# A change to a kernel

A Trainium2 kernel in raw Bass. Each change is traced through the code before it is run; then its result is given, and at the end why.

## The inputs

The reference program's inputs, by name, type and shape:

~~~text
x: float32 [4, 256, 256]
ctx_1024: float32 [4, 4096, 256]
L0_xattn_Wq1: float32 [256, 512]
L0_xattn_Wk1: float32 [256, 512]
L0_xattn_Wv1: float32 [256, 512]
L0_xattn_Wk2: float32 [256, 512]
L0_xattn_Wv2: float32 [256, 512]
L0_xattn_Wo: float32 [512, 256]
L0_xattn_bo: float32 [256]
L0_attn_ln_w: float32 [256]
L0_attn_ln_b: float32 [256]
L0_attn_r_w1: float32 [256, 128]
L0_attn_r_b1: float32 [128]
L0_attn_r_w2: float32 [128, 1]
L0_attn_r_b2: float32 [1]
L0_attn_Wq: float32 [256, 256]
L0_attn_bq: float32 [256]
L0_attn_Wk: float32 [256, 256]
L0_attn_bk: float32 [256]
L0_attn_Wv: float32 [256, 256]
L0_attn_bv: float32 [256]
L0_attn_Wo: float32 [256, 256]
L0_attn_bo: float32 [256]
L0_attn_in_w: float32 [256, 1024]
L0_attn_conv_w: float32 [512, 4]
L0_attn_conv_b: float32 [512]
L0_attn_xproj_w: float32 [512, 48]
L0_attn_dt_w: float32 [16, 512]
L0_attn_dt_b: float32 [512]
L0_attn_A_log: float32 [512, 16]
L0_attn_Dp: float32 [512]
L0_attn_out_w: float32 [512, 256]
L0_ffn_router_w: float32 [8, 256]
L0_ffn_w_gate: float32 [8, 512, 256]
L0_ffn_w_up: float32 [8, 512, 256]
L0_ffn_w_down: float32 [8, 256, 512]
~~~

## The kernel

This version passes the check below. Parts that the changes do not touch are left out, as marked.

~~~python
from contextlib import ExitStack
import numpy as np
import concourse.bass as bass
from concourse import mybir
F32 = mybir.dt.float32
F32R = mybir.dt.float32r
ALU = mybir.AluOpType
ACT = mybir.ActivationFunctionType
AX_X = mybir.AxisListType.X
P = 128
B, N1, D = 4, 256, 256
N2 = 4096
DC = D // P
QT = N1 // P
TT = B * QT
HEADS, HD = 8, 64
# ... lines 17 to 22 left out
AH, AHD = 16, 16
TOP = N1 // 4
NS = N1 - TOP
HC = P // AHD
RH = D // 2
DIN = 2 * D
CT = DIN // P
DS, DCONV = 16, 4
# ... lines 31 to 33 left out
CUBIC = 0.044715
# ... lines 35 to 53 left out
class Norm:
# ... lines 55 to 59 left out
        self.var = sb(f"{name}_var", [P, n])
# ... lines 61 to 68 left out
    def normalize(self, dve, calls, x, out):
# ... lines 70 to 77 left out
        dve.tensor_scalar(self.var[:, :], self.agg[:, :, 1], EPS, None, ALU.add).then_inc(done, 1)
# ... lines 79 to 92 left out
    def root(self, act, calls):
        act.wait_ge(self.done, calls * self.per_call + 2 * self.n + 1)
        act.activation(self.root_var[:, :], self.var[:, :], ACT.Sqrt).then_inc(self.root_done, 1)
    def tiles_done(self, calls, tiles):
        return calls * self.per_call + 2 * self.n + self.STEPS + tiles
def cross_attention(nc, x, ctxT, w, X1, ident, psum):
    wq, wk1, wk2, wv1, wv2, wo, bo = (w[n] for n in ("Wq1", "Wk1", "Wk2", "Wv1", "Wv2", "Wo", "bo"))
    ctx, sems = ExitStack(), []
    with ctx:
        def sb(name, shape, dt=F32):
            return ctx.enter_context(nc.sbuf_tensor(name, shape, dt))
        def sem(name):
            sems.append(ctx.enter_context(nc.semaphore(name)))
            return sems[-1]
        ones = sb("xa_ones", [P, P], F32R)
        ctx_hi = sb("xa_ctx_hi", [P, DC, N2], F32R)
        with nc.sbuf_tensor("xa_ctx_in", [P, DC, N2], F32) as ctx_in:
            pass
        ctx_lo = sb("xa_ctx_lo", [P, DC, N2], F32R)
        with nc.sbuf_tensor("xa_xl_T", [P, DC, B * N1], F32) as xl_T:
# ... lines 113 to 123 left out
        with nc.sbuf_tensor("xa_xl", [P, TT, D], F32) as xl:
# ... lines 125 to 177 left out
        S, M, KQ, O = psum[:, 0:4, :], psum[:, 4:6, :], psum[:, 6, :], psum[:, 7, :]
        half = (slice(0, HD), slice(HD, P))
# ... lines 180 to 212 left out
        def _(sp):
            sp.dma_start(X1[:, :, :], x.rearrange("b (t p) d -> p (b t) d", p=P)).then_inc(x_loaded, 16)
            sp.dma_start(bo_sb, bo.rearrange("(a d) -> a d", a=1).broadcast_to([P, D])).then_inc(x_loaded, 16)
            sp.dma_start(wo_sb[:, :, :], wo.rearrange("(c p) n -> p c n", p=P)).then_inc(x_loaded, 16)
# ... lines 217 to 253 left out
        def _(pool):
            pool.memset(ident[:, :], 0.0).then_inc(setup, 1)
            pool.memset(ones[:, :].bitcast(F32), 1.0).then_inc(setup, 1)
# ... lines 257 to 281 left out
            for t in range(TT):
                pool.tensor_tensor(X1[:, t, :], X1[:, t, :], bo_sb, ALU.add).then_inc(bias_added, 1)
# ... lines 284 to 293 left out
        def _(act):
# ... lines 295 to 325 left out
            def exponentials(u, j):
                n = u * HG + j
                if n >= RING:
                    act.wait_ge(pv_done, n - RING + 1)
                    act.wait_ge(summed, sums_done(n - RING))
                act.wait_ge(scores_ready, n + 1)
                nc.scalar.activation(probs[:, n % RING, :], S[:, 2 * (n % 2):2 * (n % 2) + 2, :].rearrange(
                    "p h q -> p (h q)"), ACT.Exp, scale=HD ** -0.5).then_inc(exp_done, 1)
# ... lines 334 to 371 left out
        def _(dve):
# ... lines 373 to 405 left out
            def add_probs(u, j):
                n = u * HG + j
                dve.wait_ge(exp_done, n + 1)
                if j == 1:
                    if u > 0:
                        dve.wait_ge(sums_ready, u)
                    dve.tensor_tensor(prob_sum[:, :], probs[:, (n - 1) % RING, :], probs[:, n % RING, :],
                                      ALU.add).then_inc(summed, 1)
                else:
                    dve.wait_ge(summed, sums_done(n) - 1)
                    dve.tensor_tensor(prob_sum[:, :], prob_sum[:, :], probs[:, n % RING, :],
                                      ALU.add).then_inc(summed, 1)
# ... lines 418 to 428 left out
            def add_output(b):
                dve.wait_ge(out_projected, b + 1)
                dve.tensor_tensor(X1[:, b * QT:(b + 1) * QT, :], KQ.rearrange("p (t d) -> p t d", t=QT),
                                  X1[:, b * QT:(b + 1) * QT, :], ALU.add).then_inc(x1_done, 1)
# ... lines 433 to 484 left out
        def _(pe):
# ... lines 486 to 532 left out
            def project_values(c, j, maxima):
                b, g = 2 * c // PAIRS, (j + 1) // 2
                kind = 0 if g == 0 else 1
                wv = [(wv_hi[:, kind, k, :], wv_lo[:, kind, k, :]) for k in range(DC)]
# ... lines 537 to 664 left out
            project_output(B - 1)
# ... lines 666 to 670 left out
def mixer(nc, w, X1, ident, psum):
    ctx = ExitStack()
    with ctx:
        def sb(name, shape, dt=F32):
            return ctx.enter_context(nc.sbuf_tensor(f"mx_{name}", shape, dt))
        def sem(name):
            return ctx.enter_context(nc.semaphore(f"mx_{name}"))
        NT = B * NS
        HT = NT // 2
        TH, HB, NH = TT // 2, B // 2, B * N1 // 2
        RINGS, DECAYS, LEAD = 5, 2, 2
        OWN = [s for s in range(DS) if s % 3 == 2]
        LOW = 64
        VD = AHD + 1
        def take(area, at, *dims):
# ... lines 686 to 692 stand in the diff
        b_rows = take(rows_area, 0, DS, NT)
        xs = take(rows_area, 0, TT, D)
        th = take(rows_area, 0, CT, NT)
        z = take(rows_area, 2048, 2, NH)
        inner = take(rows_area, 3072, 2, NH)
        score = take(rows_area, 4096, B * N1)
        ties = take(rows_area, 5120, TT, N1)
        xn = take(rows_area, 7168, TT, D)
        xn_T = take(rows_area, 9216, DC, B * N1)
        zt = take(rows_area, 11264, 2, 2 * NS)
        c_area = sb("c_area", [P, len(OWN) * NT])
        c_rows = take(c_area, 0, len(OWN), NT)
        e = take(c_area, 0, 2, AH, TOP)
        o = take(c_area, 2048, 2, AH, AHD)
        o_T = take(c_area, 2560, 2, DC, P)
        drive_area = sb("drive", [P, RINGS * NT])
        drive = [take(drive_area, i * NT, NT) for i in range(RINGS)]
        in_w = take(drive_area, 0, DC, 2 * DIN)
        wq = take(drive_area, 2048, DC, D)
        wk = take(drive_area, 2560, DC, D)
        wv = take(drive_area, 3072, DC, D)
        xc = sb("xc", [P, CT, NT])
        perm = take(xc[:, :, :].rearrange("p c n -> p (c n)"), 0, TT, N1)
        mixed = sb("mixed", [P, B, 2, D])
        xp = take(mixed[:, :, :, :].rearrange("p b a d -> p (b a d)"), 0, DC, B, N1)
        perm_T = sb("perm_T", [P, B, 2, N1])
        xi = sb("xi", [P, CT, B, NS + DCONV - 1])
# ... lines 720 to 725 stand in the diff
        lnw = sb("lnw", [P, D])
        lnb = sb("lnb", [P, D])
        rw1 = sb("rw1", [P, DC, RH])
        rb1 = sb("rb1", [P, 1])
        rb1_root = sb("rb1_root", [P, 1])
        rw2 = sb("rw2", [P, 1])
        rb2 = sb("rb2", [P, 1])
# ... lines 733 to 739 stand in the diff
        xproj_w = sb("xproj_w", [P, CT, RANK])
        dt_w = sb("dt_w", [DTR, DIN])
        dt_b = sb("dt_b", [P, CT])
        a_log = sb("a_log", [P, CT, DS])
        a_neg = sb("a_neg", [P, CT, DS])
        skip = sb("skip", [P, CT])
        out_w = sb("out_w", [P, CT, D])
        stats = sb("stats", [P, TT, 6])
        agg = sb("agg", [P, TT, 2])
        var = sb("var", [P, 2, TT])
# ... lines 750 to 764 left out
        ones = sb("ones", [P, P])
        before = sb("before", [P, P])
        earlier = sb("earlier", [P, QT, N1])
        columns = sb("columns", [P, N1])
        q_T = sb("q_T", [P, DC, B, TOP])
        k_T = sb("k_T", [P, DC, B, TOP])
        head_mask = sb("head_mask", [P, HC])
        k_heads = [sb(f"k_heads{i}", [P, DC, HC, TOP]) for i in range(2)]
        v2 = sb("v2", [P, B, AH // 2, 2, VD])
        top = sb("top", [P, 2, AH])
        rsum = sb("rsum", [P, 2, AH])
        probs_T = sb("probs_T", [P, 2, AH // 2, P])
        banks = [psum[:, i, :] for i in range(8)]
        decay = [psum[:, 4 + 2 * i:6 + 2 * i, :].rearrange("p a n -> p (a n)")[:, 0:NT] for i in range(DECAYS)]
        c_row = psum[:, 2:4, 0:HT]
        scratch = nc.dram_tensor("mx_scratch", (2 * DS, NT), F32, kind="Internal").ap()
        route_loaded = sem("route_loaded")
        in_loaded = sem("in_loaded")
        qkv_loaded = sem("qkv_loaded")
# ... lines 784 to 822 left out
        xp_stored = sem("xp_stored")
        perm_transposed = sem("perm_transposed")
        perm_T_stored = sem("perm_T_stored")
        inner_projected = sem("inner_projected")
# ... lines 827 to 832 stand in the diff
        conv_step = sem("conv_step")
        conv_done = sem("conv_done")
        conv_tanh = sem("conv_tanh")
        xc_done = sem("xc_done")
# ... lines 837 to 844 left out
        z_projected = sem("z_projected")
        z_tanh = sem("z_tanh")
        z_done = sem("z_done")
# ... lines 848 to 854 left out
        a_exp = sem("a_exp")
        a_ready = sem("a_ready")
        a_scored = sem("a_scored")
        top_done = sem("top_done")
        shifted = sem("shifted")
        exp_done = sem("exp_done")
        probs_transposed = sem("probs_transposed")
# ... lines 862 to 867 stand in the diff
        a_out = sem("a_out")
        attended = sem("attended")
        zeroed = sem("zeroed")
        c_spread = sem("c_spread")
# ... lines 872 to 887 left out
        def half(b):
            return slice((b % 2) * TOP, (b % 2 + 1) * TOP)
        def rest(b):
            return slice((1 - b % 2) * TOP, (2 - b % 2) * TOP)
        block = ctx.enter_context(nc.Block())
        @block.sync
        def _(sp):
            def row(v):
                return v.rearrange("(a d) -> a d", a=1).broadcast_to([P, v.shape[0]])
            chunks = "(c p) n -> p c n"
            sp.dma_start(lnw[:, :], row(w["ln_w"])).then_inc(route_loaded, 16)
            sp.dma_start(lnb[:, :], row(w["ln_b"])).then_inc(route_loaded, 16)
# ... lines 900 to 902 left out
            sp.dma_start(rb2[:, :], row(w["r_b2"])).then_inc(route_loaded, 16)
            sp.dma_start(in_w, w["in_w"].rearrange(chunks, p=P)).then_inc(in_loaded, 16)
            sp.dma_start(conv_w[:, :, :], w["conv_w"].rearrange("(c p) k -> p c k", p=P)).then_inc(conv_loaded, 16)
            sp.dma_start(conv_b[:, :], w["conv_b"]).then_inc(conv_loaded, 16)
            sp.dma_start(wq, w["Wq"].rearrange(chunks, p=P)).then_inc(qkv_loaded, 16)
            sp.dma_start(wk, w["Wk"].rearrange(chunks, p=P)).then_inc(qkv_loaded, 16)
# ... lines 909 to 915 stand in the diff
            sp.dma_start(a_log[:, :, :], w["A_log"].rearrange("(c p) k -> p c k", p=P)).then_inc(ss_loaded, 16)
            sp.dma_start(skip[:, :], w["Dp"]).then_inc(ss_loaded, 16)
            sp.dma_start(out_w[:, :, :], w["out_w"].rearrange("(c p) k -> p c k", p=P)).then_inc(ss_loaded, 16)
            sp.dma_start(wo[:, :, :], w["Wo"].rearrange(chunks, p=P)).then_inc(out_loaded, 16)
            sp.dma_start(bo[:, :], row(w["bo"])).then_inc(out_loaded, 16)
# ... lines 921 to 923 left out
            def load_b(i):
                lo, hi = GROUPS[i]
                sp.dma_start(b_rows[:, lo:hi, :].rearrange("p s n -> p (s n)"),
                             scratch[lo:hi, :].rearrange("(a s) n -> a (s n)", a=1).broadcast_to([P, (hi - lo) * NT])
# ... lines 928 to 931 left out
            sp.wait_ge(z_done, 2 * CT)
            load_b(3)
            sp.wait_ge(attended, B)
            for k, s in enumerate(OWN):
                sp.dma_start(c_rows[:, k, :], scratch[DS + s:DS + s + 1, :].broadcast_to([P, NT])
                             ).then_inc(c_loaded[k], 16)
        @block.gpsimd
        def _(pool):
            pool.memset(ones[:, :], 1.0).then_inc(consts, 1)
# ... lines 941 to 952 left out
            pool.affine_select(out=head_mask[:, :], in_=head_mask[:, :], compare_op=ALU.is_ge, fill=0.0,
                               base=0, pattern=[[-AHD, HC]], channel_multiplier=1).then_inc(masked, 1)
            pool.wait_ge(masked, 3)
            pool.affine_select(out=head_mask[:, :], in_=head_mask[:, :], compare_op=ALU.is_ge, fill=0.0,
                               base=AHD - 1, pattern=[[AHD, HC]], channel_multiplier=-1).then_inc(masked, 1)
            pool.memset(parts[:, :].bitcast(F32), 0.0).then_inc(blank, 1)
            pool.memset(pick[:, :].bitcast(F32), 0.0).then_inc(blank, 1)
# ... lines 960 to 965 stand in the diff
                if b >= 2:
                    pool.wait_ge(a_scored, b - 1)
                for c in range(DC):
                    pool.tensor_tensor(k_heads[b % 2][:, c, :, :],
                                       k_T[:, c, b, :].unsqueeze(1).broadcast_to([P, HC, TOP]),
                                       head_mask[:, :].unsqueeze(2).broadcast_to([P, HC, TOP]),
                                       ALU.mult).then_inc(k_heads_done, 1)
            for ct in range(CT):
                pool.wait_ge(delta_done, ct + 1)
                pool.tensor_tensor(dx[:, ct, :], delta[:, ct, :], xc[:, ct, :], ALU.mult).then_inc(dx_done, 1)
                if ct == 0:
                    pool.wait_ge(z_done, 2 * CT)
# ... lines 978 to 981 left out
            pool.wait_ge(dx_done, CT)
# ... lines 983 to 989 left out
            for n in range(CT * DS):
                s = n % DS
                if n + LEAD < CT * DS:
# ... lines 993 to 996 left out
                    pool.wait_ge(scanned, n + 1)
                    pool.tensor_tensor(drive[n % RINGS][:, :], drive[n % RINGS][:, :], c_rows[:, OWN.index(s), :],
                                       ALU.mult).then_inc(read_out_p, 1)
        @block.scalar
# ... lines 1001 to 1006 stand in the diff
                                     banks[t][:, 0:DC * P].rearrange("p (c q) -> p c q", c=DC),
                                     ACT.Copy).then_inc(xn_T_stored, 1)
            def store_z(h):
# ... lines 1010 to 1014 left out
                nc.scalar.activation(inner[:, h, :], banks[TH * h][:, :], ACT.Square, bias=rb1_root[:, 0:1],
                                     scale=CUBIC ** 0.5).then_inc(z_squared, 1)
            def gelu_tanh(h):
                act.wait_ge(gelu_in, h + 1)
                nc.scalar.activation(inner[:, h, :], inner[:, h, :], ACT.Tanh, scale=GELU).then_inc(tanh_done, 1)
            def add_normed(t):
                act.wait_ge(gain_ready, 2)
                act.wait_ge(scaled, t + 1)
                nc.scalar.activation(X1[:, t, :], X1[:, t, :], ACT.Identity, bias=shift[:, t:t + 1],
                                     scale=gain[:, t:t + 1]).then_inc(x1_added, 1)
# ... lines 1025 to 1038 left out
            def store_xi(n):
                ct, h = n // 2, n % 2
                act.wait_ge(inner_projected, n + 1)
                nc.scalar.activation(xi[:, ct, HB * h:HB * (h + 1), DCONV - 1:],
                                     banks[n % 2][:, 0:HT].rearrange("p (b t) -> p b t", b=HB),
                                     ACT.Copy).then_inc(xi_stored, 1)
            def conv_tanhs(ct):
                act.wait_ge(conv_done, ct + 1)
                nc.scalar.activation(th[:, ct, :], xc[:, ct, :], ACT.Tanh).then_inc(conv_tanh, 1)
            def store_qk(c):
                act.wait_ge(qkv_loaded, 16 * QKV)
                act.wait_ge(qk_projected, 2 * c + 1)
                nc.scalar.activation(q_T[:, c, :, :], banks[4 + 2 * c][:, 0:B * TOP].rearrange("p (b q) -> p b q", b=B),
                                     ACT.Identity, bias=bq[:, c:c + 1]).then_inc(qk_stored, 1)
                act.wait_ge(qk_projected, 2 * c + 2)
                nc.scalar.activation(k_T[:, c, :, :], banks[5 + 2 * c][:, 0:B * TOP].rearrange("p (b q) -> p b q", b=B),
                                     ACT.Identity, bias=bk[:, c:c + 1]).then_inc(qk_stored, 1)
            def store_v(b):
                act.wait_ge(values_ready, 2)
                act.wait_ge(v_projected, b + 1)
                for h in range(2):
# ... lines 1060 to 1091 stand in the diff
                                     ACT.Copy).then_inc(proj_stored, 1)
            def bias_steps(ct):
                for h in range(2):
                    act.wait_ge(dt_projected, 2 * ct + h + 1)
                    nc.scalar.activation(delta[:, ct, h * HT:(h + 1) * HT], banks[h][:, 0:HT], ACT.Identity,
                                         bias=dt_b[:, ct:ct + 1]).then_inc(dt_biased, 1)
            def exp_steps(ct):
                act.wait_ge(dt_abs, ct + 1)
                nc.scalar.activation(dx[:, ct, :], dx[:, ct, :], ACT.Exp, scale=-1.0).then_inc(dt_exp, 1)
            def ln_steps(ct):
                act.wait_ge(dt_exp, ct + 1)
                nc.scalar.activation(dx[:, ct, :], dx[:, ct, :], ACT.Ln, bias=1.0).then_inc(dt_ln, 1)
            def exponentials(i):
                act.wait_ge(shifted, i + 1)
                nc.scalar.activation(e[:, i, :, :], e[:, i, :, :], ACT.Exp, scale=AHD ** -0.5).then_inc(exp_done, 1)
            def store_probs_T(i):
# ... lines 1108 to 1153 stand in the diff
        @block.vector
        def _(dve):
            def normalize_tile(t):
                dve.wait_ge(scaled, t + 1)
                dve.scalar_tensor_tensor(xn[:, t, :], xs[:, t, :], rstd[:, 1, t:t + 1], lnb[:, :],
                                         ALU.mult, ALU.add).then_inc(xn_ready, 1)
# ... lines 1160 to 1165 left out
            dve.tensor_scalar(var[:, 0, :], agg[:, :, 1], EPS, None, ALU.add).then_inc(normed, 1)
            dve.tensor_scalar(var[:, 1, :], agg[:, :, 1], 1.0 + EPS, EPS * EPS, ALU.mult, ALU.add).then_inc(normed, 1)
            dve.wait_ge(route_loaded, 16 * ROUTE)
            dve.wait_ge(consts, 6)
            for h in range(2):
                dve.memset(v2[h * TOP:(h + 1) * TOP, :, :, h, AHD:VD], 1.0).then_inc(values_ready, 1)
            dve.tensor_scalar(rw2_bc[:, :], ones[:, :], rw2[:, 0:1], None, ALU.mult).then_inc(rw2_ready, 1)
            dve.tensor_scalar(rb1_root[:, :], rb1[:, :], CUBIC ** 0.5, None, ALU.mult).then_inc(bias_scaled, 1)
            for t in range(TT):
                dve.scalar_tensor_tensor(xs[:, t, :], X1[:, t, :], agg[:, t, 0:1], lnw[:, :],
                                         ALU.subtract, ALU.mult).then_inc(scaled, 1)
                if t == TH - 1:
# ... lines 1178 to 1182 left out
                    dve.scalar_tensor_tensor(factor[:, :, :], square[:, :, :], -0.5, var[:, :, :], ALU.mult,
                                             ALU.mult).then_inc(normed, 1)
                    dve.wait_ge(normed, 2 * TT + 5)
                    dve.scalar_tensor_tensor(rstd[:, :, :], factor[:, :, :], 1.5, guess[:, :, :], ALU.add,
# ... lines 1187 to 1192 left out
            dve.tensor_scalar(gain[:, :], rstd[:, 0, :], 1.0, None, ALU.add).then_inc(gain_ready, 1)
            dve.scalar_tensor_tensor(shift[:, :], agg[:, :, 0], -1.0, rstd[:, 0, :], ALU.mult,
                                     ALU.mult).then_inc(gain_ready, 1)
            def gelu_inner(h):
                dve.wait_ge(z_squared, h + 1)
                dve.wait_ge(z_stored, h + 1)
                dve.scalar_tensor_tensor(inner[:, h, :], inner[:, h, :], 1.0, z[:, h, :], ALU.add,
# ... lines 1200 to 1204 left out
            def store_scores(h):
                dve.wait_ge(scored, h + 1)
                dve.tensor_scalar(score[:, h * NH:(h + 1) * NH], banks[TH * h + 1][:, :], 0.5, rb2[:, 0:1],
                                  ALU.mult, ALU.add).then_inc(score_stored, 1)
            def rank_tokens(h):
# ... lines 1210 to 1221 left out
                for t in tiles:
                    all_scores = score[:, (t // QT) * N1:(t // QT + 1) * N1]
                    dve.wait_ge(ties_done, t + 1)
                    dve.scalar_tensor_tensor(ties[:, t, :], all_scores, score_col[:, t:t + 1],
                                             ties[:, t, :], ALU.is_gt, ALU.add).then_inc(above_done, 1)
                dve.wait_ge(above_done, TH * (h + 1))
                dve.tensor_reduce(rank[:, at], ties[:, at, :], AX_X, ALU.add).then_inc(rank_done, 1)
                dve.wait_ge(rank_done, h + 1)
                dve.tensor_scalar(other[:, at], rank[:, at], float(TOP), None, ALU.is_ge).then_inc(other_done, 1)
                dve.tensor_scalar(base[:, at], rank[:, at], float(NS), None, ALU.add).then_inc(base_done, 1)
            def place_tokens(h):
# ... lines 1233 to 1242 left out
                dve.tensor_tensor(place[:, at], diff2[:, at], base[:, at], ALU.add).then_inc(placed, 1)
# ... lines 1244 to 1248 left out
            def store_xp(b):
                dve.wait_ge(permuted, b + 1)
                dve.tensor_copy(xp[:, :, b, :], banks[(0, 1, 4, 5)[b]][:, :].rearrange("p (c q) -> p c q", c=DC)
                                ).then_inc(xp_stored, 1)
# ... lines 1253 to 1267 left out
            for at in (0, LOW):
                dve.tensor_copy(pick[at:at + RANK, :], ident[0:RANK, 0:RANK]).then_inc(pick_ready, 1)
            def convolve(ct):
                dve.wait_ge(xi_stored, 2 * ct + 2)
                out = xc[:, ct, :].rearrange("p (b t) -> p b t", b=B)
                dve.tensor_scalar(out, xi[:, ct, :, 0:NS], conv_w[:, ct, 0:1], conv_b[:, ct:ct + 1],
                                  ALU.mult, ALU.add).then_inc(conv_step, 1)
                for j in range(1, DCONV):
                    dve.wait_ge(conv_step, (DCONV - 1) * ct + j)
                    dve.scalar_tensor_tensor(out, xi[:, ct, :, j:j + NS], conv_w[:, ct, j:j + 1], out,
                                             ALU.mult, ALU.add).then_inc(
                                                 conv_step if j < DCONV - 1 else conv_done, 1)
            def gate_inputs(ct):
                dve.wait_ge(conv_tanh, ct + 1)
                dve.scalar_tensor_tensor(xc[:, ct, :], th[:, ct, :], 1.0, xc[:, ct, :], ALU.add,
                                         ALU.mult).then_inc(xc_done, 1)
            dve.wait_ge(conv_halved, 2)
            dve.wait_ge(perm_transposed, B)
# ... lines 1286 to 1293 left out
            def attend(i):
# ... lines 1295 to 1299 left out
                for c in range(DC):
                    last = dve.tensor_tensor(e[:, i, c * HC:(c + 1) * HC, :], s[c],
                                             top[:, i, c * HC:(c + 1) * HC].unsqueeze(2).broadcast_to([P, HC, TOP]),
                                             ALU.subtract)
                last.then_inc(shifted, 1)
            def gate(m):
                dve.wait_ge(z_tanh, m + 1)
                dve.scalar_tensor_tensor(
                    z_gate[:, m // 2, HB * (m % 2):HB * (m % 2 + 1), :],
                    zt[:, m % 2, :].rearrange("p (b t) -> p b t", b=HB), 1.0,
                    banks[4 + m % 2][:, 0:HT].rearrange("p (b t) -> p b t", b=HB),
                    ALU.add, ALU.mult).then_inc(z_done, 1)
            def size_steps(ct):
                dve.wait_ge(dt_biased, 2 * ct + 2)
                dve.scalar_tensor_tensor(dx[:, ct, :], delta[:, ct, :], -1.0, delta[:, ct, :], ALU.mult,
                                         ALU.max).then_inc(dt_abs, 1)
            def finish_steps(ct):
                dve.wait_ge(dt_ln, ct + 1)
# ... lines 1318 to 1368 stand in the diff
                    at = slice(h * HT, (h + 1) * HT)
                    dve.scalar_tensor_tensor(xc[:, ct, at], xc[:, ct, at], skip[:, ct:ct + 1],
                                             banks[h][:, 0:HT], ALU.mult, ALU.add).then_inc(skipped, 1)
                dve.wait_ge(skipped, 2 * ct + 2)
# ... lines 1373 to 1375 left out
            for n in range(CT * DS):
# ... lines 1377 to 1379 left out
                dve.tensor_tensor_scan(drive[n % RINGS][:, :], decay[n % DECAYS], drive[n % RINGS][:, :], 0.0,
                                       ALU.mult, ALU.add).then_inc(scanned, 1)
# ... lines 1382 to 1389 left out
            finish(CT - 1)
            for b in range(B):
                dve.wait_ge(out_projected, 2 * b + 1)
                dve.tensor_copy(mixed[:, b, 0, :], banks[4 + 2 * (b % 2)][:, 0:D]).then_inc(mixed_done, 1)
                dve.wait_ge(out_projected, 2 * b + 2)
                dve.tensor_copy(mixed[rest(b), b, 1, :], banks[5 + 2 * (b % 2)][rest(b), 0:D]).then_inc(mixed_done, 1)
            for t in range(TT):
                dve.wait_ge(scattered, t + 1)
                dve.tensor_tensor(X1[:, t, :], X1[:, t, :], banks[t % 4][:, 0:D], ALU.add).then_inc(added, 1)
        @block.tensor
        def _(pe):
            def turn_tile(t):
                pe.wait_ge(xn_ready, t + 1)
                for c in range(DC):
                    i = pe.transpose(banks[t][:, c * P:(c + 1) * P], xn[:, t, c * P:(c + 1) * P], ident[:, :])
# ... lines 1405 to 1467 left out
            def project_inner(n, xi_first):
                ct, h = n // 2, n % 2
                for d in range(DC):
                    i = pe.matmul(banks[xi_first + n % 2][:, 0:HT],
                                  in_w[:, d, (ct if xi_first == 0 else CT + ct) * P:
                                       (ct + 1 if xi_first == 0 else CT + ct + 1) * P],
                                  xp[:, d, HB * h:HB * (h + 1), 0:NS], start=(d == 0), stop=(d == DC - 1))
                return i
            def project_inputs(n):
                pe.wait_ge(xp_stored, HB * (n % 2 + 1))
# ... lines 1478 to 1480 left out
            def project_gates(m):
                if m < 2:
                    pe.wait_ge(qk_stored, 2)
                else:
                    pe.wait_ge(z_done, m - 1)
                project_inner(m, 4).then_inc(z_projected, 1)
            def project_qk(c):
                for k, (bank, weights) in enumerate(((4 + 2 * c, wq), (5 + 2 * c, wk))):
                    for d in range(DC):
                        i = pe.matmul(banks[bank][:, 0:B * TOP], weights[:, d, c * P:(c + 1) * P],
                                      xp[:, d, :, NS:N1], start=(d == 0), stop=(d == DC - 1))
                    i.then_inc(qk_projected, 1)
# ... lines 1493 to 1503 stand in the diff
                for h in range(2):
                    i = pe.matmul(banks[h][0:RANK, 0:HT], xproj_w[:, ct, :], xc[:, ct, h * HT:(h + 1) * HT],
                                  start=(ct == 0), stop=(ct == CT - 1))
                if ct == CT - 1:
                    i.then_inc(projected, 1)
            def project_steps(ct):
                pe.wait_ge(proj_stored, 2)
                for h in range(2):
                    if ct > 0:
                        pe.wait_ge(dt_biased, 2 * ct - 1 + h)
                    pe.matmul(banks[h][:, 0:HT], dt_w[:, ct * P:(ct + 1) * P],
                              proj[0:DTR, h * HT:(h + 1) * HT], start=True, stop=True).then_inc(dt_projected, 1)
            def score_heads(b):
                first = 2 if b < 2 else 0
                pe.wait_ge(k_heads_done, DC * (b + 1))
                if b < 2:
                    pe.wait_ge(v_stored, 2 * B)
                else:
                    pe.wait_ge(dt_biased, 2 * CT)
                for c in range(DC):
                    i = pe.matmul(banks[first + c][half(b), :], q_T[:, c, b, :],
                                  k_heads[b % 2][:, c, :, :].rearrange("p h k -> p (h k)"),
                                  start=True, stop=True)
                i.then_inc(a_scored, 1)
            def turn_probs(i):
# ... lines 1529 to 1546 stand in the diff
            def turn_heads(i):
# ... lines 1548 to 1560 stand in the diff
            project_inputs(0)
            permute(2)
            permute(3)
            turn_permutation(2)
            turn_permutation(3)
            for n in range(1, 2 * CT):
                project_inputs(n)
            pe.wait_ge(qkv_loaded, 16 * QKV)
            pe.wait_ge(perm_T_stored, B)
            project_qk(0)
            project_qk(1)
            pe.wait_ge(ss_loaded, 16 * SSM)
            pe.wait_ge(xi_stored, 2 * CT)
# ... lines 1574 to 1595 stand in the diff
            turn_probs(0)
# ... lines 1597 to 1607 stand in the diff
            pe.wait_ge(proj_split, 1)
            def spread_row(s):
                r = DTR + DS + s
                for h in range(2):
                    i = pe.matmul(banks[2 + h][:, 0:HT], pick[:, r:r + 1].broadcast_to([P, P]),
                                  parts[:, h * HT:(h + 1) * HT], start=True, stop=True)
                i.then_inc(c_spread, 1)
            spread_row(0)
            for n in range(CT * DS):
# ... lines 1617 to 1619 left out
                else:
                    pe.wait_ge(read_out_v, n - pool_reads(n) + 1)
                    following = n + 2 if (n + 1) % DS in OWN else n + 1
                    if following < CT * DS:
# ... lines 1624 to 1626 left out
                for h in range(2):
                    i = pe.matmul(banks[h][:, 0:HT], ident[:, :], drive[n % RINGS][:, h * HT:(h + 1) * HT],
                                  start=(s == 0), stop=(s == DS - 1))
                i.then_inc(summed, 1)
            pe.wait_ge(gated, CT)
            for b in range(B):
                for a in range(2):
# ... lines 1634 to 1636 left out
                    n = P if a == 0 else NS - P
                    for ct in range(CT):
                        i = pe.matmul(banks[4 + 2 * (b % 2) + a][m, 0:D],
                                      xc[:, ct, b * NS + a * P:b * NS + a * P + n], out_w[:, ct, :],
                                      start=(ct == 0), stop=(ct == CT - 1))
                    i.then_inc(out_projected, 1)
            for t in range(TT):
# ... lines 1644 to 1647 left out
                for a in range(2):
                    i = pe.matmul(banks[t % 4][:, 0:D], perm_T[:, b, a, (t % QT) * P:(t % QT + 1) * P],
                                  mixed[:, b, a, :], start=(a == 0), stop=(a == 1))
                i.then_inc(scattered, 1)
def experts(nc, w, X1, out, ident, banks):
    ctx = ExitStack()
    with ctx:
        def sb(name, shape, dt=F32):
            return ctx.enter_context(nc.sbuf_tensor(f"ex_{name}", shape, dt))
        def sem(name):
            return ctx.enter_context(nc.semaphore(f"ex_{name}"))
# ... lines 1659 to 1707 left out
        down_done = [sem(f"down_done{half}") for half in range(2)]
# ... lines 1709 to 1715 left out
        def _(sp):
# ... lines 1717 to 1733 left out
            for half in range(2):
                tiles = slice(half * TH, (half + 1) * TH)
                sp.wait_ge(added, (E - 1) * TT + (half + 1) * TH + OPEN)
# ... lines 1737 to 1739 left out
        def _(pool):
# ... lines 1741 to 1752 left out
            def low_parts(e, half):
                pool.wait_ge(down_done[half], e * TH + OPEN)
# ... lines 1755 to 1777 left out
        def _(act):
# ... lines 1779 to 1798 left out
            def expert(e, k, up_next, down_next):
                for n in range(GU):
                    half, c = n // HC2, n % HC2
# ... lines 1802 to 1804 left out
                    nc.scalar.activation(tanh[:, n % 2, :], banks[2 * (n % 2)][:, :], ACT.Tanh,
                                         scale=0.5).then_inc(tanh_done, 1)
                    if c == 0:
                        act.wait_ge(down_done[half], e * TH + OPEN)
# ... lines 1809 to 1821 left out
        def _(dve):
# ... lines 1823 to 1846 left out
            dve.tensor_tensor(same[:, :, :, :], same[:, :, :, :],
                              less[:, :, :].unsqueeze(1).broadcast_to([P, TT, E, E]), ALU.mult).then_inc(step, 1)
            dve.wait_ge(step, 5)
            dve.tensor_tensor(above[:, :, :, :], above[:, :, :, :], same[:, :, :, :], ALU.add).then_inc(step, 1)
            dve.wait_ge(step, 6)
            dve.tensor_reduce(rank[:, :, :], above[:, :, :, :], AX_X, ALU.add).then_inc(step, 1)
# ... lines 1853 to 1857 left out
            dve.tensor_reduce(csum[:, :], chosen[:, :, :], AX_X, ALU.add).then_inc(step, 1)
# ... lines 1859 to 1865 left out
            def pieces(e, half):
                for c in range(HC2):
# ... lines 1868 to 1870 left out
                    dve.scalar_tensor_tensor(gated[:, n % 2, :], tanh[:, n % 2, :], 1.0, banks[b][:, :],
                                             ALU.add, ALU.mult).then_inc(gated_done, 1)
# ... lines 1873 to 1876 left out
            def add(e, half):
                for t in range(half * TT // 2, (half + 1) * TT // 2):
                    dve.wait_ge(down_done[half], e * TH + t % TH + 1 + OPEN)
                    dve.scalar_tensor_tensor(X1[:, t, :], banks[4 + t % 4][:, 0:D],
                                             combine[:, t, bass.ds(e, 1)], X1[:, t, :],
                                             ALU.mult, ALU.add).then_inc(added, 1)
# ... lines 1883 to 1892 left out
        def _(pe):
# ... lines 1894 to 1922 left out
            def down(k, e, half):
                for t in range(half * TT // 2, (half + 1) * TT // 2):
                    if t == half * TT // 2:
                        pe.wait_ge(h_split, e * GU + (half + 1) * HC2 + BUFFERS)
# ... lines 1927 to 1938 left out
                    i.then_inc(down_done[half], 1)
# ... lines 1940 to 1955 left out
def program(nc, x, ctxT, xattn, attn, ffn, out):
    ctx = ExitStack()
    with ctx:
        X1 = ctx.enter_context(nc.sbuf_tensor("X1", [P, TT, D], F32))
        ident = ctx.enter_context(nc.sbuf_tensor("ident", [P, P], F32))
        psum = ctx.enter_context(nc.psum_tensor("psum", [P, 8, 512], F32))
        banks = [psum[:, i, :] for i in range(8)]
# ... lines 1963 to 1993 left out
~~~

## The check

Each version is built for the chip and then run in the instruction-level simulator with its race detector on. The run must end, and the outputs must be finite and agree with the reference within bounds. A version can fail by a data race, a semaphore race, a deadlock, NaN or inf, wrong values, a read of memory that it has not written, or a refusal by the build. The simulator fills memory that was never written with NaN and refuses most reads of bytes that still belong to an earlier tile.

## Change 1, to the kernel above

~~~diff
--- before.py
+++ after.py
@@ -686,7 +686,7 @@
             n = 1
             for d in dims:
                 n *= d
-            names = "abcd"[:len(dims)]
+            names = "abcde"[:len(dims)]
             return area[:, at:at + n].rearrange(f"p ({' '.join(names)}) -> p {' '.join(names)}",
                                                 **dict(zip(names, dims)))
         rows_area = sb("rows", [P, DS * NT])
@@ -720,6 +720,7 @@
         dx = take(xi[:, :, :, :].rearrange("p c b t -> p (c b t)"), 0, CT, NT)
         z_gate = sb("z_gate", [P, CT, B, NS])
         delta = sb("delta", [P, CT, NT])
+        xa = take(delta[:, :, :].rearrange("p c n -> p (c n)"), 2 * NT, DC, B, 2, TOP)
         proj = sb("proj", [RANK, NT])
         parts = sb("parts", [P, NT], F32R)
         pick = sb("pick", [P, RANK], F32R)
@@ -733,7 +734,8 @@
         wo = sb("wo", [P, DC, D])
         bq = sb("bq", [P, DC])
         bk = sb("bk", [P, DC])
-        bv = sb("bv", [1, D])
+        bv = sb("bv", [P, D])
+        warm = sb("warm", [P, 1])
         bo = sb("bo", [P, D])
         conv_w = sb("conv_w", [P, CT, DCONV])
         conv_b = sb("conv_b", [P, CT])
@@ -827,6 +829,7 @@
         xi_stored = sem("xi_stored")
         qk_projected = sem("qk_projected")
         qk_stored = sem("qk_stored")
+        xa_stored = sem("xa_stored")
         k_heads_done = sem("k_heads_done")
         v_projected = sem("v_projected")
         v_stored = sem("v_stored")
@@ -862,6 +865,7 @@
         probs_T_stored = sem("probs_T_stored")
         o_ready = sem("o_ready")
         rsum_done = sem("rsum_done")
+        o_scaled = sem("o_scaled")
         o_stored = sem("o_stored")
         o_transposed = sem("o_transposed")
         o_T_stored = sem("o_T_stored")
@@ -909,7 +913,7 @@
             sp.dma_start(wv, w["Wv"].rearrange(chunks, p=P)).then_inc(qkv_loaded, 16)
             sp.dma_start(bq[:, :], w["bq"]).then_inc(qkv_loaded, 16)
             sp.dma_start(bk[:, :], w["bk"]).then_inc(qkv_loaded, 16)
-            sp.dma_start(bv[:, :], w["bv"].rearrange("(a d) -> a d", a=1)).then_inc(qkv_loaded, 16)
+            sp.dma_start(bv[:, :], row(w["bv"])).then_inc(qkv_loaded, 16)
             sp.dma_start(xproj_w[:, :, :], w["xproj_w"].rearrange("(c p) k -> p c k", p=P)).then_inc(ss_loaded, 16)
             sp.dma_start(dt_w[:, :], w["dt_w"]).then_inc(ss_loaded, 16)
             sp.dma_start(dt_b[:, :], w["dt_b"]).then_inc(ss_loaded, 16)
@@ -960,6 +964,10 @@
             pool.wait_ge(conv_loaded, 32)
             pool.tensor_scalar(conv_w[:, :, :], conv_w[:, :, :], 0.5, None, ALU.mult).then_inc(conv_halved, 1)
             pool.tensor_scalar(conv_b[:, :], conv_b[:, :], 0.5, None, ALU.mult).then_inc(conv_halved, 1)
+            for b in range(B):
+                pool.wait_ge(xp_stored, b + 1)
+                for twice in range(2):
+                    pool.tensor_copy(xa[:, :, b, twice, :], xp[:, :, b, NS:N1]).then_inc(xa_stored, 1)
             pool.wait_ge(masked, 4)
             pool.wait_ge(qk_stored, 2 * DC)
             for b in range(B):
@@ -1001,6 +1009,7 @@
         def _(act):
             act.wait_ge(normed, 2 * TT + 2)
             nc.scalar.activation(root_var[:, :, :], var[:, :, :], ACT.Sqrt).then_inc(root_done, 1)
+            nc.scalar.activation(warm[:, :], var[:, 0, 0:1], ACT.Tanh)
             def store_xn_T(t):
                 act.wait_ge(xn_transposed, t + 1)
                 nc.scalar.activation(xn_T[:, :, t * P:(t + 1) * P],
@@ -1060,32 +1069,33 @@
                     at = slice(h * TOP, (h + 1) * TOP)
                     nc.scalar.activation(v2[at, b, :, h, 0:AHD], banks[2 + b % 2][at, 0:D].rearrange(
                         "p (a h e) -> p a h e", a=AH // 2, h=2)[:, :, h, :], ACT.Copy).then_inc(v_stored, 1)
+            def z_tanhs(m):
+                act.wait_ge(z_projected, m + 1)
+                if m >= 2:
+                    act.wait_ge(z_done, m - 1)
+                nc.scalar.activation(zt[:, m % 2, :], banks[4 + m % 2][:, 0:HT], ACT.Tanh, scale=0.5).then_inc(z_tanh, 1)
             for b in range(HB):
                 store_perm_T(b)
             store_xi(0)
             for b in range(HB, B):
                 store_perm_T(b)
-            for n in range(1, 2 * CT - 1):
+            for n in range(1, 5):
                 store_xi(n)
             conv_tanhs(0)
-            store_xi(2 * CT - 1)
+            for n in range(5, 2 * CT):
+                store_xi(n)
+            conv_tanhs(1)
             store_qk(0)
-            conv_tanhs(1)
             store_qk(1)
             store_v(0)
+            conv_tanhs(2)
             store_v(1)
+            store_v(2)
+            store_v(3)
             act.wait_ge(ss_loaded, 16 * SSM)
             nc.scalar.activation(a_neg[:, :, :], a_log[:, :, :], ACT.Exp).then_inc(a_exp, 1)
-            conv_tanhs(2)
-            store_v(2)
-            store_v(3)
-            def z_tanhs(m):
-                act.wait_ge(z_projected, m + 1)
-                if m >= 2:
-                    act.wait_ge(z_done, m - 1)
-                nc.scalar.activation(zt[:, m % 2, :], banks[4 + m % 2][:, 0:HT], ACT.Tanh, scale=0.5).then_inc(z_tanh, 1)
+            conv_tanhs(3)
             z_tanhs(0)
-            conv_tanhs(3)
             act.wait_ge(projected, 1)
             for h in range(2):
                 nc.scalar.activation(proj[:, h * HT:(h + 1) * HT], banks[h][0:RANK, 0:HT],
@@ -1108,46 +1118,47 @@
                 for n in range(2):
                     act.wait_ge(probs_transposed, 2 * i + n + 1)
                     nc.scalar.activation(probs_T[:, i, 4 * n:4 * n + 4, :],
-                                         banks[6 + n][:, :].rearrange("p (a q) -> p a q", a=4),
+                                         banks[(6, 0)[i] + n][:, :].rearrange("p (a q) -> p a q", a=4),
                                          ACT.Copy).then_inc(probs_T_stored, 1)
             def store_o_T(i):
                 act.wait_ge(o_transposed, i + 1)
-                nc.scalar.activation(o_T[:, i, :, :], banks[7][:, 0:DC * P].rearrange(
+                nc.scalar.activation(o_T[:, i, :, :], banks[(7, 1)[i]][:, 0:DC * P].rearrange(
                     "p (c q) -> p c q", c=DC), ACT.Copy).then_inc(o_T_stored, 1)
+            exponentials(0)
             z_tanhs(1)
             bias_steps(0)
-            exponentials(0)
+            z_tanhs(2)
             bias_steps(1)
-            z_tanhs(2)
-            bias_steps(2)
             exp_steps(0)
             z_tanhs(3)
-            bias_steps(3)
+            bias_steps(2)
             exp_steps(1)
             z_tanhs(4)
+            bias_steps(3)
             exp_steps(2)
-            store_probs_T(0)
-            exp_steps(3)
-            z_tanhs(5)
-            exponentials(1)
-            z_tanhs(6)
             act.wait_ge(blank, 2)
             nc.scalar.activation(parts[0:RANK, :], proj[:, :], ACT.Copy).then_inc(proj_hi_done, 1)
+            exp_steps(3)
+            store_probs_T(0)
+            exponentials(1)
+            z_tanhs(5)
+            for ct in range(CT):
+                ln_steps(ct)
+            store_probs_T(1)
+            z_tanhs(6)
             store_o_T(0)
             z_tanhs(7)
-            store_probs_T(1)
-            for ct in range(CT):
-                ln_steps(ct)
             store_o_T(1)
             act.wait_ge(a_ready, 1)
             act.wait_ge(delta_done, 1)
-            act.wait_ge(zeroed, 1)
             for n in range(CT * DS):
                 ct, s = n // DS, n % DS
                 if s == 0 and ct > 0:
                     act.wait_ge(delta_done, ct + 1)
                 if n >= DECAYS:
                     act.wait_ge(scanned, n - DECAYS + 1)
+                else:
+                    act.wait_ge(zeroed, n + 1)
                 nc.scalar.activation(decay[n % DECAYS].rearrange("p (b t) -> p b t", b=B)[:, :, 1:NS],
                                      delta[:, ct, :].rearrange("p (b t) -> p b t", b=B)[:, :, 1:NS], ACT.Exp,
                                      scale=a_neg[:, ct, s:s + 1]).then_inc(decay_done, 1)
@@ -1318,51 +1329,56 @@
                 dve.scalar_tensor_tensor(delta[:, ct, :], delta[:, ct, :], 0.0, dx[:, ct, :],
                                          ALU.max, ALU.add).then_inc(delta_done, 1)
             def normalize_heads(i):
-                heads = banks[6][:, 0:AH * VD].rearrange("p (h e) -> p h e", h=AH)
+                heads = banks[(6, 0)[i]][:, 0:AH * VD].rearrange("p (h e) -> p h e", h=AH)
                 dve.wait_ge(o_ready, i + 1)
                 dve.reciprocal(rsum[:, i, :], heads[:, :, AHD]).then_inc(rsum_done, 1)
                 dve.wait_ge(rsum_done, i + 1)
                 dve.tensor_tensor(o[:, i, :, :], heads[:, :, 0:AHD],
-                                  rsum[:, i, :].unsqueeze(2).broadcast_to([P, AH, AHD]), ALU.mult).then_inc(o_stored, 1)
+                                  rsum[:, i, :].unsqueeze(2).broadcast_to([P, AH, AHD]), ALU.mult).then_inc(o_scaled, 1)
+                dve.wait_ge(o_scaled, i + 1)
+                flat = o[:, i, :, :].rearrange("p h e -> p (h e)")
+                dve.tensor_tensor(flat, flat, bv[:, :], ALU.add).then_inc(o_stored, 1)
             def add_attended(i):
                 dve.wait_ge(a_out, i + 1)
                 dve.wait_ge(out_loaded, 32)
                 if i == 0:
                     dve.wait_ge(z_projected, 2 * CT)
                 for b in range(2 * i, 2 * i + 2):
-                    dve.tensor_tensor(mixed[half(b), b, 1, :], banks[7][half(b), 0:D], bo[half(b), :],
+                    dve.tensor_tensor(mixed[half(b), b, 1, :], banks[(7, 1)[i]][half(b), 0:D], bo[half(b), :],
                                       ALU.add).then_inc(attended, 1)
+            def zero_starts(i):
+                dve.memset(decay[i].rearrange("p (b t) -> p b t", b=B)[:, :, 0:1], 0.0).then_inc(zeroed, 1)
             attend(0)
             gate(0)
+            dve.wait_ge(a_exp, 1)
+            dve.tensor_scalar(a_neg[:, :, :], a_neg[:, :, :], -1.0, None, ALU.mult).then_inc(a_ready, 1)
+            gate(1)
             size_steps(0)
-            gate(1)
+            gate(2)
             size_steps(1)
-            gate(2)
+            gate(3)
             size_steps(2)
-            gate(3)
+            gate(4)
             size_steps(3)
             attend(1)
-            gate(4)
-            gate(5)
-            normalize_heads(0)
-            dve.wait_ge(a_exp, 1)
-            dve.tensor_scalar(a_neg[:, :, :], a_neg[:, :, :], -1.0, None, ALU.mult).then_inc(a_ready, 1)
-            gate(6)
             dve.wait_ge(proj_hi_done, 1)
             dve.tensor_tensor(parts[LOW:LOW + RANK, :], proj[:, :], parts[0:RANK, :].bitcast(F32),
                               ALU.subtract).then_inc(proj_split, 1)
-            gate(7)
-            add_attended(0)
+            gate(5)
+            normalize_heads(0)
             finish_steps(0)
-            normalize_heads(1)
             finish_steps(1)
             finish_steps(2)
             finish_steps(3)
+            gate(6)
+            normalize_heads(1)
+            add_attended(0)
+            dve.wait_ge(attended, 2)
+            zero_starts(1)
+            gate(7)
+            dve.wait_ge(z_done, 2 * CT)
+            zero_starts(0)
             add_attended(1)
-            dve.wait_ge(attended, B)
-            for i in range(DECAYS):
-                last = dve.memset(decay[i].rearrange("p (b t) -> p b t", b=B)[:, :, 0:1], 0.0)
-            last.then_inc(zeroed, 1)
             def finish(ct):
                 dve.wait_ge(summed, DS * (ct + 1))
                 for h in range(2):
@@ -1493,11 +1509,11 @@
             def project_values(b):
                 if b >= 2:
                     pe.wait_ge(v_stored, 2 * (b - 1))
-                for h in range(2):
-                    out = banks[2 + b % 2][h * TOP:(h + 1) * TOP, 0:D]
-                    for d in range(DC):
-                        pe.matmul(out, xp[:, d, b, NS:N1], wv[:, d, :], start=(d == 0), stop=False)
-                    i = pe.matmul(out, ones[0:1, 0:TOP], bv[:, :], start=False, stop=True)
+                if b == 0:
+                    pe.wait_ge(xa_stored, 2 * B)
+                for d in range(DC):
+                    i = pe.matmul(banks[2 + b % 2][:, 0:D], xa[:, d, b, :, :].rearrange("p a q -> p (a q)"),
+                                  wv[:, d, :], start=(d == 0), stop=(d == DC - 1))
                 i.then_inc(v_projected, 1)
             def project_states(ct):
                 pe.wait_ge(xc_done, ct + 1)
@@ -1529,18 +1545,16 @@
                 pe.wait_ge(exp_done, i + 1)
                 flat = e[:, i, :, :].rearrange("p h k -> p (h k)")
                 for n in range(2):
-                    if i == 1:
-                        pe.wait_ge((o_stored, attended)[n], (1, 2)[n])
                     for a in range(4):
                         pair = 4 * n + a
-                        last = pe.transpose(banks[6 + n][:, a * P:(a + 1) * P],
+                        last = pe.transpose(banks[(6, 0)[i] + n][:, a * P:(a + 1) * P],
                                             flat[:, pair * P:(pair + 1) * P], ident[:, :])
                     last.then_inc(probs_transposed, 1)
             def weigh_values(i):
                 pe.wait_ge(probs_T_stored, 2 * i + 2)
                 for b in range(2 * i, 2 * i + 2):
                     for pair in range(AH // 2):
-                        last = pe.matmul(banks[6][half(b), pair * 2 * VD:(pair + 1) * 2 * VD],
+                        last = pe.matmul(banks[(6, 0)[i]][half(b), pair * 2 * VD:(pair + 1) * 2 * VD],
                                          probs_T[:, i, pair, half(b)],
                                          v2[:, b, pair, :, :].rearrange("p h e -> p (h e)"), start=True, stop=True)
                 last.then_inc(o_ready, 1)
@@ -1548,13 +1562,13 @@
                 pe.wait_ge(o_stored, i + 1)
                 flat = o[:, i, :, :].rearrange("p h e -> p (h e)")
                 for c in range(DC):
-                    last = pe.transpose(banks[7][:, c * P:(c + 1) * P], flat[:, c * P:(c + 1) * P], ident[:, :])
+                    last = pe.transpose(banks[(7, 1)[i]][:, c * P:(c + 1) * P], flat[:, c * P:(c + 1) * P], ident[:, :])
                 last.then_inc(o_transposed, 1)
             def project_attended(i):
                 pe.wait_ge(o_T_stored, i + 1)
                 pe.wait_ge(out_loaded, 32)
                 for c in range(DC):
-                    last = pe.matmul(banks[7][:, 0:D], o_T[:, i, c, :], wo[:, c, :],
+                    last = pe.matmul(banks[(7, 1)[i]][:, 0:D], o_T[:, i, c, :], wo[:, c, :],
                                      start=(c == 0), stop=(c == DC - 1))
                 last.then_inc(a_out, 1)
             pe.wait_ge(in_loaded, 16)
@@ -1574,22 +1588,22 @@
             project_states(0)
             project_values(0)
             project_values(1)
-            project_states(1)
             project_values(2)
             project_values(3)
+            project_states(1)
             score_heads(0)
             score_heads(1)
             project_states(2)
             project_gates(0)
+            project_states(3)
             project_gates(1)
-            project_states(3)
             project_steps(0)
+            project_gates(2)
             project_steps(1)
-            project_gates(2)
+            project_gates(3)
             project_steps(2)
-            project_gates(3)
+            project_gates(4)
             project_steps(3)
-            project_gates(4)
             score_heads(2)
             score_heads(3)
             pe.wait_ge(qk_stored, 2 * DC)
@@ -1597,11 +1611,11 @@
             project_gates(5)
             weigh_values(0)
             project_gates(6)
+            turn_probs(1)
             turn_heads(0)
+            weigh_values(1)
+            project_attended(0)
             project_gates(7)
-            project_attended(0)
-            turn_probs(1)
-            weigh_values(1)
             turn_heads(1)
             project_attended(1)
             pe.wait_ge(pick_ready, 2)
~~~

### Trace

**Step 1. The diff in its order.**
- `names` widens to "abcde".
- `xa` is a new view in `delta`, starting at element 2*NT, shape DC, B, 2, TOP.
- `bv` becomes [P, D], and `warm` [P, 1] is new.
- Semaphores `xa_stored` and `o_scaled` are new.
- The `bv` load uses `row(...)`.
- Pool gains eight copies from `xp` to `xa`.
- ACT gains a Tanh into `warm`. `z_tanhs` moves up, and the xi, conv, qk, v and later calls are reordered.
- `probs_T`, heads and `o_T` for i=1 move from banks 6/7 to banks 0/1.
- ACT's single `zeroed` wait becomes `zeroed >= n + 1` for n < DECAYS.
- DVE adds `bv` after scaling, `zero_starts(i)` replaces the final memset loop, and calls are reordered.
- PE `project_values` reads `xa` at full width. `turn_probs` loses its waits on `o_stored` and `attended`, and calls are reordered.

**Step 2. Does `xa` fit, and is it clobbered?** NS = 192, so NT = 768. `xa` holds 2*4*2*64 = 1024 elements, covering 1536 to 2559 of 3072. That lies on `delta` ct 2 and part of ct 3. The first overwriter is `bias_steps(2)` on ACT, after `store_v(3)`, which waits `v_projected >= 4`. PE has then finished reading `xa`. The four names a to d suffice. Closed.

**Step 3. Is `xa` complete before PE reads it?** Pool copies batch b after `xp_stored >= b + 1`, two increments per batch, eight in all. `project_values(0)` waits `xa_stored` at 2*B = 8. Each copy is [P, 2, 64] on both sides, SBUF only, so it is legal on Pool. Later writes to `mixed`, which shares bytes with `xp`, wait `z_projected >= 8`. PE raises that after its `xa_stored` wait, which orders the Pool reads.

**Step 4. Is the value arithmetic still right?** lhsT is [128, 128] with the 64 tokens twice, so output partitions 0:64 and 64:128 both carry the values, as `store_v` expects. The bias moves past softmax. Weights divided by their sum total one, so adding `bv` to normalized `o` is equal. Column 16*(2*pair+h)+e of `o` matches `bv`. DVE reads `bv` after `o_ready`, which PE raises after `qkv_loaded >= 16 * QKV`. The in-place add waits `o_scaled >= i + 1`, so it sees finished data. `warm` reads `var` after the `normed` wait, and nobody reads `warm`. Space grows only by that small tensor.

**Step 5. Can the front half deadlock?** ACT stores xi 0 to 4 and then runs `conv_tanhs(0)`, which needs `conv_done` 1 and thus only two xi tiles. `conv_tanhs(1)` follows all eight. `store_v(0)` needs `project_states(0)`, which needs `xc_done` 1. PE runs all four value projections before `project_states(1)`, so `store_v(3)` preceding `conv_tanhs(3)` makes no cycle. Value waits: b=2 needs `v_stored` 2 and b=3 needs 4, both reachable at two increments per batch. DVE lines 1286 to 1293, the call order there, are left out.

**Step 6. Can the gate and step section deadlock?** First trip: `z_tanhs(0)`, then `gate(0)` gives `z_done` 1, which frees `project_gates(2)`. `project_steps(1)` waits `dt_biased` 1 and 2, supplied by `bias_steps(0)`. Middle: `project_gates(4)` waits `z_done` 3 from `gate(2)`, whose `z_tanh` 3 came before `bias_steps(1)`. `exp_steps(3)` needs `size_steps(3)`, behind `gate(4)`, and `z_tanhs(4)` is already issued. Last: `project_gates(7)` waits `z_done` 6 from `gate(5)`. `z_tanhs(7)` needs `z_projected` 8 and `z_done` 6, and `gate(7)` then gets `z_tanh` 8. No cycle appears.

**Step 7. Do the removed `turn_probs` waits matter?** For i=1 PE writes banks 0 and 1. `score_heads(2)` and `(3)` put scores there after `dt_biased >= 8`. `attend(1)` raises `shifted` 2, ACT raises `exp_done` 2, and PE waits for it, so the score reads are behind. `weigh_values(1)` writes bank 0 after `probs_T_stored >= 4`. `turn_heads(1)` writes bank 1 after `o_stored` 2. The old waits guarded banks 6 and 7, which i=1 no longer touches.

**Step 8. Which decay area does each `zeroed` value stand for?** `decay[0]` is banks 4 and 5: the first 768 columns, hence all of bank 4 and columns 0:256 of bank 5. `decay[1]` is banks 6 and 7. DVE's tail reads:

`add_attended(0)`, `wait_ge(attended, 2)`, `zero_starts(1)`, `gate(7)`, `wait_ge(z_done, 2 * CT)`, `zero_starts(0)`.

So `zeroed` becomes 1 when `decay[1]` is zeroed, and 2 when `decay[0]` is. ACT does `act.wait_ge(zeroed, n + 1)`, so n=0 waits for 1 and then writes `decay[0]`. The count names the other area.

**Step 9. Does another wait hold ACT at n=0 behind `gate(7)`?** ACT's preceding waits are `z_done >= 6` in `z_tanhs(7)`, `o_transposed >= 2` in `store_o_T(1)`, `a_ready >= 1`, and `delta_done >= 1`. `o_transposed` 2 follows PE `turn_heads(1)`, which waits `o_stored` 2 from `normalize_heads(1)`, earlier on DVE than `gate(7)`. `z_projected` 8 follows `z_done` 6, also earlier. `a_ready` and `delta_done` are also earlier than `gate(7)`. None covers `z_done` 8 or `zeroed` 2.

**Step 10. Do the bytes overlap?** `gate(7)` reads `banks[4 + 7 % 2][:, 0:HT]`, that is bank 5 columns 0:384. ACT at n=0 writes positions b*192+1 to b*192+191 of `decay[0]`. Positions from 512 up fall on bank 5 columns 0:256, except column 64. The overlap is direct. Both operations become ready once `zero_starts(1)` ends, on two engines with nothing between them. In addition, the `zero_starts(0)` memset touches banks 4 and 5 while ACT may be writing them. The Trainium skill's PSUM page states that two engines in one bank and quadrant at once raise a collision, even at disjoint columns.

**Step 11. Remaining places.** At n=1 ACT waits 2, by when both areas are zeroed. For n >= 2 the `scanned` waits apply. `zero_starts(1)` is behind the bank 7 reads through `attended` 2, and bank 6 was last read by `normalize_heads(0)`. `spread_row(0)` uses banks 2 and 3, last read by `attend(0)`.

**Step 12. Weighing.** No earlier fault is visible. The missing order between ACT's first decay write and DVE's `gate(7)` read of bank 5 exists on every schedule, so a race detector should report it whatever the timing. Wrong gate values would be a consequence met later. The forecast is a data race in PSUM bank 5, or on banks 4 and 5 with the memset.

Verdict before the run: it fails with a data race (chance of passing: 4 in 100).

### Result

The version failed with a data race.

~~~text
PsumBankConflict: PSUM bank conflict (core 0): Activation WRITE(psum) and the earlier DVE READ(psum) both use PSUM bank 5, partitions 0-31, and nothing orders them: the earlier instruction is DVE instruction #970 and engine Activation is only synchronized with DVE instructions through #969.
Prior Instruction I-16858 : DVE TensorScalarPtr wait:S[mx_z_tanh]>=8 out=[dt.float32@mx_z_gate_set+2688:[[3072, 128], [1, 384]]] in=[dt.float32@mx_rows_set+11648:[[12288, 128], [1, 384]], 1, dt.float32@psum_set+2560:[[4096, 128], [1, 384]]] op0=AluOpType.add reverse0=False op1=AluOpType.mult reverse1=False apply_transpose=False is_tensor_scalar_addr=False is_scalar_tensor_tensor=True is_tensor_tensor_scan=False negate_second_output=False  update:S[mx_z_done]++1
Current Instruction I-16463 : ACT Activation wait:S[mx_zeroed]>=1 out=[dt.float32@psum_set+2049:[[4096, 128], [192, 4], [1, 191]]] in=[dt.float32@mx_delta_set+1:[[3072, 128], [192, 4], [1, 191]], 0, dt.float32@mx_a_neg_set:[[64, 128], [1, 1]], 0] func=ActivationFunctionType.Exp  update:S[mx_decay_done]++1
~~~

## Trying a fix

Steps 8 to 10 found this fault. ACT's I-16463, released by `mx_zeroed` >= 1, starts at psum column 2049, in `decay[0]`; DVE's I-16858 is `gate(7)`, instruction #970, reading bank 5. ACT is synchronized only through #969, `zero_starts(1)`, so the first write needs count 2.

~~~diff
--- before.py
+++ after.py
@@ -1159,5 +1159,5 @@
                     act.wait_ge(scanned, n - DECAYS + 1)
                 else:
-                    act.wait_ge(zeroed, n + 1)
+                    act.wait_ge(zeroed, DECAYS)
                 nc.scalar.activation(decay[n % DECAYS].rearrange("p (b t) -> p b t", b=B)[:, :, 1:NS],
                                      delta[:, ct, :].rearrange("p (b t) -> p b t", b=B)[:, :, 1:NS], ACT.Exp,
~~~

`zeroed` reaches 2 only with `zero_starts(0)`, which DVE runs after `gate(7)` and its `z_done` wait, so the first write follows the bank 5 read and both memsets. No cycle arises: `z_tanhs(7)` and `store_o_T(1)` precede this wait on ACT, and `add_attended(1)` follows the memset. The memset order and the new bank layout stay. The remaining risk is a second fault, hidden so far, in the reordered calls or the left-out lines; the printed ones show none. Chance of passing: 88 in 100.

The patched version passed the check.

The run confirms that the patched version passes the check in the simulator; it was not run on a chip. The patch cures the fault. It gives up the staggered start: the first increment of `zeroed` no longer releases ACT, so the early `zero_starts(1)` does not let ACT's first decay write overlap `gate(7)`. The wait at n=1 adds no order, since ACT has already passed count 2 at n=0. The printed code shows no other place to mend.

## Why change 1 failed

The deciding rule, in the message and the Trainium skill's PSUM page alike, is that two engines need ordering per bank and quadrant. The page measures such an overlap as an error with corrupted reads. ACT could also overwrite gate inputs first. On a chip the failing version could therefore end with that error or give wrong values; it was not run there.

Before the change, `last.then_inc(zeroed, 1)` came after every gate and both memsets, so one count covered both areas.

The trace in hindsight. Steps 8 to 10 decided it, and the message agrees with them. Step 10 is loose where it says that both operations become ready once `zero_starts(1)` ends: `gate(7)` also waits `z_tanh` 8, and ACT must first pass `store_o_T(1)`. Neither wait orders the two. The second hazard in step 10, the `zero_starts(0)` memset beside ACT's write, is not in the message; the patched version does not have it, since ACT waits for that memset's increment. Step 5 left DVE's call order in unprinted lines, and the last-reader claim of step 11 about banks 2 and 3 rests on the unprinted part of `attend`. The failing run reached this conflict without an earlier report, and the patched version passed, which settles these doubts for the simulator.

To carry over. When one completion increment is split into one per buffer, match each count to the buffer that the producer's order finishes at that count, and check every other access to those buffers, and in PSUM to their banks, that the old single wait also covered.
